# A change to a kernel

A Trainium2 kernel in raw Bass. Each change is traced through the code before it is run; then its result is given, and at the end why.

## The inputs

From the reference program:

~~~python
kernel_name = 'mk_early_fusion_d1_tok_img1024_r4_8daf4b'
~~~

The reference program's inputs, by name, type and shape:

~~~text
x: float32 [32, 3, 96, 96]
txt: float32 [32, 32, 256]
L0_tok_ln1_g: float32 [768]
L0_tok_ln1_b: float32 [768]
L0_tok_W_proj: float32 [768, 256]
L0_tok_b_proj: float32 [256]
L0_tok_ln2_g: float32 [256]
L0_tok_ln2_b: float32 [256]
L0_tok_cls_token: float32 [1, 1, 256]
L0_tok_pos_emb: float32 [1, 37, 256]
L0_attn_q_w: float32 [16, 64, 256]
L0_attn_q_b: float32 [16, 1, 64]
L0_attn_k_w: float32 [16, 64, 256]
L0_attn_k_b: float32 [16, 1, 64]
L0_attn_v_w: float32 [16, 64, 256]
L0_attn_v_b: float32 [16, 1, 64]
L0_attn_l_w: float32 [256, 1024]
L0_attn_l_b: float32 [1, 256]
L0_ffn_w_g: float32 [256, 8]
L0_ffn_c_fc: float32 [8, 256, 1024]
L0_ffn_c_proj: float32 [8, 1024, 256]
~~~

## The kernel

This version passes the check below. Parts that the changes do not touch are left out, as marked.

~~~python
from contextlib import ExitStack
import concourse.bass as bass
from concourse import mybir
F32 = mybir.dt.float32
F32R = mybir.dt.float32r
BF16 = mybir.dt.bfloat16
I32 = mybir.dt.int32
U32 = mybir.dt.uint32
ALU = mybir.AluOpType
ACT = mybir.ActivationFunctionType
AX = mybir.AxisListType.X
BATCH, SEQ, D = 32, 69, 256
NPATCH, NTXT, PD = 36, 32, 768
HEADS, HD = 16, 64
NEXP, FF, TOPK = 8, 1024, 2
TOKENS = BATCH * SEQ
CAP = TOPK * 5 * TOKENS // (4 * NEXP)
# ... lines 18 to 23 left out
PAIRS = HEADS // 2
PT = BATCH * NPATCH // 128
# ... lines 26 to 29 left out
NOW = 3
BPG = 4
GROUPS = BATCH // BPG
GT = BPG * SEQ
TPG = 3
TR = GT // TPG
TILES = GROUPS * TPG
NQKV = 3 * PAIRS
UNITS = 2 * BPG
BANKS = 4
# ... lines 40 to 47 left out
XT = 6
XR = 128
# ... lines 50 to 53 left out
CHOICES = TOPK * NEXP
PARTS = 2
SPOTS = NEXP * PARTS * XT
PICKS = 11
PLACED = 4
SPREAD = 4
# ... lines 60 to 88 left out
PATCH_RUNS = [patch_runs(p) for p in range(PT)]
def moved(p, last):
    return 16 * sum(len(PATCH_RUNS[i]) for i in range(p, last + 1, 4))
# ... lines 92 to 94 left out
class Step:
    def __init__(self, i, k=None, span=1):
        self.i, self.k, self.span = i, k, span
    def of(self, f):
        if self.k is None:
            return f(self.i)
        return self.k * (f(self.i + self.span) - f(self.i)) + f(self.i)
# ... lines 102 to 118 left out
def bank_uses():
    last = GROUPS - 1
# ... lines 121 to 123 left out
    order += [("slide", last, 0), ("ytr", last, 0), ("ytr", last, 1), ("logit", last, 0), ("rank", last, 0),
              ("table", last, 0)]
    return {use: (n % BANKS, n // BANKS + 1) for n, use in enumerate(order)}
def unit_uses(m):
# ... lines 128 to 146 left out
    if g >= 1 and not more and u == 5:
        uses += [("table", g - 1, 0)]
# ... lines 149 to 154 left out
    if g >= 2 and u == 3:
        uses += [("table", g - 2, 0)]
# ... lines 157 to 161 left out
def program(nc, patches, txt, ln1_g, ln1_b, w_proj, b_proj, ln2_g, ln2_b, cls, pos,
            w_qkv, b_qkv, w_l, b_l, w_g, c_fc, c_proj, ident_in, id_parts, out):
    USE = bank_uses()
    x2_dram = nc.dram_tensor("token_rows", (TOKENS, ROW), F32, kind="Internal").ap()
    ctx = ExitStack()
    with ctx:
# ... lines 168 to 179 left out
        held = sb("held", [128, TILES * D])
        rows = held[0:TR, :].rearrange("p (t d) -> p t d", d=D)
        xg = [held[0:XR, i * XT * ROW:(i + 1) * XT * ROW].rearrange("p (t n) -> p t n", n=ROW) for i in range(2)]
        ids = sb("ids", [TR, TILES, 1], I32)
        parts_of = sb("parts_of", [TR, TILES, PARTS])
# ... lines 185 to 191 left out
        sign = sb("sign", [TR, TOPK, NEXP])
# ... lines 193 to 200 left out
        best = sb("best", [TR, TOPK, TPG])
        first = sb("first", [TR, TOPK, TPG])
# ... lines 203 to 205 left out
        prob = sb("prob", [TR, TOPK, TPG])
        part = sb("part", [TR, TOPK, TPG, NEXP])
        chosen = sb("chosen", [TR, TPG, TOPK, NEXP])
# ... lines 209 to 211 left out
        place = sb("place", [TR, TPG * TOPK])
        reached = sb("reached", [TR, TPG * TOPK, XT + 1])
        tile_no = sb("tile_no", [TR, TPG * TOPK])
        row_no = sb("row_no", [TR, TPG * TOPK])
        in_row = sb("in_row", [TR, TPG * TOPK, XR], BF16)
        in_tile = sb("in_tile", [TR, TPG * TOPK, XT])
        tile_id = sb("tile_id", [TR, TPG * TOPK, PARTS, XT])
        in_spot = sb("in_spot", [TR, TPG * TOPK, NEXP, PARTS * XT], BF16)
        table = sb("table", [XR, TOPK * NEXP, PARTS, XT])
        token = sb("token", [XR, TOPK * NEXP, XT])
# ... lines 222 to 228 left out
        wl_hi = sb("wl_hi", [128, PAIRS, D], F32R, bmem)
        wl_lo = sb("wl_lo", [128, PAIRS, D], F32R, bmem)
        qkv = [sb(f"qkv{i}", [128, 3, GT], F32, bmem) for i in range(RING)]
        with ExitStack() as rmem:
            raw0 = sb("raw0", [128, PAIRS * D + KP * D + 3 * PD], F32, rmem)
        ctx1 = [sb(f"ctx1_{i}", [128, PAIRS, GT], F32R, bmem) for i in range(2)]
# ... lines 235 to 249 left out
        ctx0 = [sb(f"ctx0_{i}", [128, PAIRS, GT], F32R, bmem) for i in range(2)]
# ... lines 251 to 287 left out
        wl_raw = flat0[:, 0:PAIRS * D].rearrange("p (k n) -> p k n", k=PAIRS)
        at = PAIRS * D
# ... lines 290 to 295 left out
        with ExitStack() as smem:
# ... lines 297 to 308 left out
            late_b = raw1[:, at:at + XT + 1].bitcast(BF16).rearrange("p (n t) -> p n t", n=PARTS)
# ... lines 310 to 338 left out
        s_const, s_wp, s_gain, s_bp, s_small, s_wll, s_pos, s_ident, s_class, s_text = (
            sem(n) for n in ("s_const", "s_wp", "s_gain", "s_bp", "s_small", "s_wll", "s_pos", "s_ident", "s_class", "s_text"))
# ... lines 341 to 349 left out
        s_wp_hi, s_wp_lo, s_wq_hi, s_wq_lo, s_wq_lo2, s_wl_hi, s_wl_lo, s_gb, s_cs, s_sums = (
            sem(n) for n in ("s_wp_hi", "s_wp_lo", "s_wq_hi", "s_wq_lo", "s_wq_lo2", "s_wl_hi", "s_wl_lo", "s_gb", "s_cs", "s_sums"))
        s_full = [sem(f"s_full{i}") for i in range(BANKS)]
        s_free = [sem(f"s_free{i}") for i in range(BANKS)]
# ... lines 354 to 362 left out
        s_reach, s_in_row, s_spread, s_blank, s_parts = (
            sem(n) for n in ("s_reach", "s_in_row", "s_spread", "s_blank", "s_parts"))
# ... lines 365 to 374 left out
        def use(kind, step, shift, c):
            bank = USE[(kind, step.i + shift, c)][0]
            return bank, lambda i: USE[(kind, i + shift, c)][1]
# ... lines 378 to 382 left out
        def _(sp):
            def load_patch(i):
                sp.dma_start(patch[i], patches[i]).then_inc(s_patch[i], 16)
            def load_wq(n):
                w = slice(n * PIECE, (n + 1) * PIECE)
                sp.dma_start(wq_raw[:, :, w], w_qkv.rearrange("(k p) n -> p k n", p=128)[:, :, w]).then_inc(s_wql[n], 16)
            def move_rows(i):
                if i % 2:
                    sp.wait_ge(s_zrow, i // 2 + 1)
                else:
                    sp.wait_ge(s_zmul, i + 1)
                for n, m, t, r in PATCH_RUNS[i]:
                    sp.dma_start(rows[r:r + m, t, :], z_row[i % 4][n:n + m, :]).then_inc(s_rows[i % 4], 16)
# ... lines 396 to 402 left out
            sp.dma_start(bp_sb[0:3, :], b_proj.broadcast_to([3, D])).then_inc(s_bp, 16)
            sp.dma_start(g2_sb[:, :], ln2_g.broadcast_to([128, D])).then_inc(s_small, 16)
            load_patch(2)
            load_wq(0)
            load_patch(3)
            load_wq(1)
            load_patch(4)
            load_wq(2)
            for b in range(BPG):
                t, r = divmod(b * SEQ, TR)
                sp.dma_start(every[r:r + 1, t, :, :], cls.unsqueeze(1).broadcast_to([1, GROUPS, D])).then_inc(s_class, 16)
            txt_seq = txt.rearrange("(g b) s d -> b s g d", b=BPG)
# ... lines 415 to 434 stand in the diff
            move_rows(PT - 1)
            out_tile = out.rearrange("(t p) d -> p t d", p=TR)
            def store_h(g):
                sp.wait_ge(s_h2, g + 1)
                sp.dma_start(out_tile[:, g * TPG:(g + 1) * TPG, :], h2[:, :, :]).then_inc(s_h2_out, 16)
            for g in range(GROUPS - 1):
                store_h(g)
            def load_fc(e):
# ... lines 443 to 445 left out
            bank, n = USE[("qkv", ALL - 3, 1)]
            sp.wait_ge(s_full[bank], n)
            load_fc(slice(0, 1))
            load_pj(slice(0, 1))
# ... lines 450 to 463 left out
        def _(pool):
# ... lines 465 to 477 left out
            pool.iota(carry[:, :], pattern=[[CAP - 1, TOPK], [0, NEXP]], base=0, channel_multiplier=0,
# ... lines 479 to 481 left out
            pool.iota(sign[:, :, :], pattern=[[-2, TOPK], [0, NEXP]], base=1, channel_multiplier=0,
# ... lines 483 to 489 left out
            pool.memset(table[:, :, :, :], 0.0).then_inc(s_masks, 1)
            pool.iota(ids[:, :, :], pattern=[[TR, TILES], [0, 1]], base=0, channel_multiplier=1).then_inc(s_masks, 1)
# ... lines 492 to 500 left out
            def root_patches(i):
# ... lines 502 to 510 left out
                pool.tensor_copy(a_six[i % 4][:, :, 0:3:2], a_mv[i % 4][:, 0:2].unsqueeze(2).broadcast_to([128, 2, 2]))\
                    .then_inc(s_a_std, 1)
                pool.wait_ge(s_a_std, STD * i + 3)
                pool.tensor_tensor(a_six[i % 4][:, :, 1], a_mv[i % 4][:, 0:2], f32(a_six[i % 4][:, :, 0]), ALU.subtract)\
                    .then_inc(s_a_std, 1)
            def root_rows(i):
# ... lines 517 to 519 left out
                if p:
                    pool.wait_ge(s_z_rs, rooted(i) - 1)
                    pool.tensor_scalar(z_nm[:, :], z_mv[p][:, 0:1], z_rs[p][:, 0:1], -1.0, ALU.mult, ALU.mult).then_inc(s_z_rs, 1)
            def scale_odd(i):
                z = z_row[i % 4][:, :]
                pool.wait_ge(s_zmul, i + 1)
                pool.tensor_tensor(z, z, g2_sb[:, :], ALU.mult).then_inc(s_zrow, 1)
            def low_wq(n):
                w = slice(n * PIECE, (n + 1) * PIECE)
                pool.wait_ge(s_wq_hi, n + 1)
                pool.tensor_tensor(wq_lo[:, 0, w], wq_raw[:, 0, w], f32(wq_hi[:, 0, w]), ALU.subtract).then_inc(s_wq_lo, 1)
            def rows_here(last):
                for p in range(4):
                    pool.wait_ge(s_rows[p], moved(p, last))
# ... lines 534 to 539 left out
                pool.dma_start(pos_in[r:r + m, t, :], pos[n:n + m, :]).then_inc(s_pos, 16)
            root_patches(0)
            for _, n, r, t, m in SHIFT_RUNS:
                pool.dma_start(pos_sb[r:r + m, t, :], ln2_b.broadcast_to([m, D])).then_inc(s_pos, 16)
            root_patches(1)
            pool.wait_ge(s_small, 16)
            for i in range(PT):
                root_rows(i)
                if i + 2 < PT:
# ... lines 549 to 559 stand in the diff
                    pool.wait_ge(s_text, 16 * len(TEXT_RUNS))
                    rows_here(1)
                    add_positions(Step(0), 0)
                if i == 5:
                    root_in(Step(0), 0)
            for n in range(NOW - 1, 4):
                low_wq(n)
            rows_here(2)
            pool.wait_ge(s_texts, 16 * len(TEXT_RUNS))
            add_positions(Step(0), 1)
            low_wq(4)
            def root_mid(st, shift):
# ... lines 572 to 575 left out
                t = slice(g * TPG, (g + 1) * TPG) if st.k is None else bass.ds(g * TPG, TPG)
                pool.tensor_copy(sent[:, :, D:D + 1].bitcast(I32), ids[:, t, :]).then_inc(s_ids, 1)
            def weigh(st, shift):
# ... lines 579 to 581 left out
                pool.tensor_tensor(gap[:, :], best[:, 1, :], best[:, 0, :], ALU.subtract).then_inc(s_gap, 1)
                wait(pool, s_egap, st, lambda i: i + shift + 1)
                pool.tensor_tensor(denom[:, :], e_gap[:, :], minus1[0:TR, :], ALU.subtract).then_inc(s_prob, 1)
# ... lines 585 to 587 left out
                pool.tensor_tensor(prob[:, 1, :], prob[:, 0, :], e_gap[:, :], ALU.mult).then_inc(s_prob, 1)
                before(3)
                for k in range(TOPK):
                    pool.tensor_tensor(part[:, k, :, :], chosen[:, :, k, :],
                                       prob[:, k, :].unsqueeze(2).broadcast_to([TR, TPG, NEXP]), ALU.mult).then_inc(s_prob, 1)
# ... lines 593 to 600 left out
            def spread(st, shift):
                def before(n):
                    wait(pool, s_spread, st, lambda i: SPREAD * (i + shift) + n)
                g = st.of(lambda i: i + shift)
                t = slice(g * TPG, (g + 1) * TPG) if st.k is None else bass.ds(g * TPG, TPG)
                wait(pool, s_reach, st, lambda i: i + shift + 1)
                pool.tensor_tensor(in_tile[:, :, :], reached[:, :, 0:XT], reached[:, :, 1:XT + 1], ALU.subtract)\
                    .then_inc(s_spread, 1)
                before(1)
                for n in range(PARTS):
                    pool.tensor_tensor(tile_id[:, :, n, :].rearrange("p (t k) s -> p t k s", k=TOPK),
                                       in_tile[:, :, :].rearrange("p (t k) s -> p t k s", k=TOPK),
                                       parts_of[:, t, n:n + 1].unsqueeze(3).broadcast_to([TR, TPG, TOPK, XT]), ALU.mult)\
                        .then_inc(s_spread, 1)
                before(3)
# ... lines 616 to 621 stand in the diff
                                   tile_id[:, :, :, :].rearrange("p c n s -> p c (n s)").unsqueeze(2)
                                   .broadcast_to([TR, TPG * TOPK, NEXP, PARTS * XT]), ALU.mult).then_inc(s_spread, 1)
            def root_last():
                last = GROUPS - 1
                pool.wait_ge(s_m_ln, 3 * last + 2)
                pool.tensor_tensor(fall[:, :], m_mv[:, :, 0], minus1[0:TR, :], ALU.mult).then_inc(s_fall, 1)
                pool.wait_ge(s_sent, 16 * last)
                root(m_rs[:, :], Step(GROUPS), s_m_ln, lambda i: 3 * i, s_m_rs)
                pool.wait_ge(s_fall, 1)
                pool.wait_ge(s_m_rs, GROUPS)
                pool.tensor_tensor(fall[:, :], fall[:, :], m_rs[:, :], ALU.mult).then_inc(s_fall, 1)
                pool.tensor_copy(sent[:, :, D:D + 1].bitcast(I32), ids[:, last * TPG:TILES, :]).then_inc(s_ids, 1)
            def weigh_last():
                last = GROUPS - 1
                pool.wait_ge(s_pick, PICKS * last + 7)
                pool.tensor_tensor(gap[:, :], best[:, 1, :], best[:, 0, :], ALU.subtract).then_inc(s_share, 1)
                pool.wait_ge(s_share, 1)
                pool.tensor_tensor(gap[:, :], gap[:, :], m_rs[:, :], ALU.mult).then_inc(s_gap, 1)
# ... lines 640 to 644 left out
                pool.tensor_tensor(part[:, 1, :, :], chosen[:, :, 1, :],
                                   e_gap[:, :].unsqueeze(2).broadcast_to([TR, TPG, NEXP]), ALU.mult).then_inc(s_prob, 1)
                pool.wait_ge(s_prob, 6 * last + 1)
                pool.tensor_tensor(part[:, 0, :, :], part[:, 1, :, :], chosen[:, :, 0, :], ALU.add).then_inc(s_prob, 1)
                pool.wait_ge(s_prob, 6 * last + 2)
                pool.wait_ge(s_denom, 2)
                pool.tensor_tensor(sent[:, :, D + 1:], part[:, 0, :, :],
                                   prob[:, 0, :].unsqueeze(2).broadcast_to([TR, TPG, NEXP]), ALU.mult).then_inc(s_prob, 1)
# ... lines 653 to 670 left out
            def stage_b(g):
                if g >= 2:
                    spread(Step(g), -2)
                if g + 1 < GROUPS:
                    root_in(Step(g), 1)
                if g == 0:
                    low_wq(5)
                    rows_here(PT - 1)
                if g + 2 < GROUPS:
                    add_positions(Step(g), 2)
                if g == 0:
                    pool.wait_ge(s_masks, 13)
                    pool.wait_ge(s_parts, 16)
# ... lines 684 to 688 left out
                    store_x2(Step(g), -1)
            for g in range(GROUPS):
                stage_b(g)
            spread(Step(GROUPS), -2)
            fetch_soon()
            root_last()
            weigh_last()
            pool.wait_ge(s_prob, 6 * (GROUPS - 1) + 3)
# ... lines 697 to 703 stand in the diff
                    pool.memset(xg[p][:, :, D:D + 1].bitcast(I32), FAR).then_inc(s_blank, 1)
                wait(pool, s_blank, st, lambda i: i + shift + 1)
                wait_apart(pool, s_found_ix, st, lambda i: i + shift + 1)
                for t, n in list(enumerate(SIZES))[SOON if st.k is None and st.i + shift == 0 else 0:]:
                    pool.indirect_dma_start(xg[p][0:n, t, :], None, x2_dram,
                                            bass.IndirectOffsetOnAxis(ap=found_ix[p][0:n, t:t + 1].bitcast(U32), axis=0),
                                            bounds_check=TOKENS - 1, oob_is_err=False).then_inc(s_xg[p][t * 2 // XT], 16)
            pool.wait_ge(s_sent, 16 * (GROUPS - 1))
# ... lines 712 to 729 left out
        def _(act):
            def high_patches(i):
# ... lines 732 to 734 left out
                for h in range(2):
                    act.activation(pT_hi[i % 2][:, 3 * h:3 * h + 3, :],
                                   pair[i % 2][:, h, 0:384].rearrange("p (k n) -> p k n", k=3), ACT.Copy).then_inc(s_pT_hi, 1)
            def put_stats(i):
# ... lines 739 to 741 left out
                act.activation(stat_row[i % 2][:, :], vt_ps[0:6, 0:128], ACT.Copy).then_inc(s_stat, 1)
            def scale_rows(i):
# ... lines 744 to 750 left out
                else:
                    act.wait_ge(s_z1, i // 2 + 1)
                    act.activation(z, z, ACT.Copy, scale=z_rs[p][:, 0:1]).then_inc(s_zmul, 1)
# ... lines 754 to 757 left out
            def high_wq(n):
                w = slice(n * PIECE, (n + 1) * PIECE)
                act.wait_ge(s_wql[n], 16)
                act.activation(wq_hi[:, :, w], wq_raw[:, :, w], ACT.Copy).then_inc(s_wq_hi, 1)
            def put_qkv(m, j):
                bank, nth = USE[("qkv", m, j)]
                act.wait_ge(s_full[bank], nth)
                c = 3 * (m % UNITS) + j
                act.activation(qkv[m % RING][:, j, :], shared[bank][:, 0:GT], ACT.Identity,
                               bias=bq_sb[:, c:c + 1]).then_inc(s_free[bank], 1)
            def put_xT(st, shift, blocks=range(KD)):
                for c in blocks:
                    bank, nth = use("xt", st, shift, c)
                    wait(act, s_full[bank], st, nth)
                    act.activation(xT_hi[(st.i + shift) % 2][:, c, :], shared[bank][:, 0:GT], ACT.Copy).then_inc(s_xT_hi, 1)
# ... lines 773 to 777 left out
            def put_ctx(st, u):
                wait(act, s_ctx, st, lambda i: UNITS * i + u + 1)
                act.activation(ctx_hi[st.i % 2][:, u, :], ct_ps[:, 0:GT], ACT.Copy).then_inc(s_c_hi, 1)
            def put_y(st, shift, blocks=range(KD)):
                for c in blocks:
                    bank, nth = use("proj", st, shift, c)
                    wait(act, s_full[bank], st, nth)
                    act.activation(yT[:, c, :], shared[bank][:, 0:GT], ACT.Identity,
                                   bias=bl_sb[:, c:c + 1]).then_inc(s_free[bank], 1)
# ... lines 787 to 789 left out
            def put_x2T(st, shift):
                for c in range(KD):
                    bank, nth = use("x2t", st, shift, c)
                    wait(act, s_full[bank], st, nth)
                    act.activation(x2T[:, c, :], shared[bank][:, 0:GT], ACT.Copy).then_inc(s_free[bank], 1)
# ... lines 795 to 797 left out
            for k in range(KP):
                act.activation(wp_hi[:, k, :], wp_raw[:, k, :], ACT.Copy, scale=g1_sb[:, k:k + 1]).then_inc(s_wp_hi, 1)
            for i in range(PT):
                if i + 1 < PT:
                    high_patches(i + 1)
                put_stats(i)
                if i == PT - 1:
                    put_xT(Step(0), 0)
                if i >= 1:
                    scale_rows(i - 1)
                if i + PBUF < PT:
# ... lines 809 to 826 stand in the diff
                    put_qkv(m, j)
# ... lines 828 to 833 stand in the diff
                    bank, nth = USE[("ytr", GROUPS - 1, n)]
                    copied = act.activation(h2[:, a:b, :], shared[bank][0:TR, 0:(b - a) * D].rearrange("p (t d) -> p t d", d=D),
                                            ACT.Copy).then_inc(s_free[bank], 1)
                bank, nth = USE[("ytr", GROUPS - 1, 0)]
                act.wait_ge(s_free[bank], nth)
                bank, nth = USE[("ytr", GROUPS - 1, 1)]
                act.wait_ge(s_free[bank], nth)
                act.sem_inc(s_h2, 1)
            def split_fc(st, shift, q):
                wait(act, s_fcl, st, lambda i: 16 * (i + shift + 1))
                wait(act, s_mid, st, lambda i: KF * (i + shift))
                w = slice(q * FF // 4, (q + 1) * FF // 4)
                act.activation(fc_hi[:, :, w], raw_fc[:, :, w], ACT.Copy).then_inc(s_fc_hi, 1)
            def split_pj(st, q):
                wait(act, s_pjl, st, lambda i: 16 * (i + 1))
                wait(act, s_y, st, lambda i: XT * i)
                w = slice(q * KF // 4, (q + 1) * KF // 4)
                act.activation(pj_hi[:, w, :], raw_pj[:, w, :], ACT.Copy).then_inc(s_pj_hi, 1)
            def put_first(h, c):
                a, b = HALVES[h]
                act.wait_ge(s_xe, KD * h + c + 1)
                act.activation(xe_hi[:, c, a:b], (vt_ps, ct_ps)[c][:, 0:b - a], ACT.Copy).then_inc(s_xe_hi, 1)
            def unit(m):
# ... lines 857 to 869 left out
                    put_x2T(Step(g), -1)
                if m + LEAD < ALL:
                    put_qkv(m + LEAD, 0)
                    put_qkv(m + LEAD, 1)
                if m == ALL - 2:
                    for q in range(4):
                        split_fc(Step(0), 0, q)
                if m + 1 < ALL:
# ... lines 878 to 883 stand in the diff
                unit(m)
            act.activation(warm[:, :], plus_half[:, :], ACT.Gelu)
            split_pj(Step(0), 0)
            put_ctx(Step(GROUPS - 1), UNITS - 1)
            split_pj(Step(0), 1)
            put_y(Step(GROUPS), -1)
            put_first(0, 0)
            put_first(0, 1)
# ... lines 892 to 896 left out
            def put_xe(st, shift, pieces=range(2 * KD)):
                for n in pieces:
# ... lines 899 to 902 left out
                    act.activation(xe_hi[:, c, a:b], bank[:, 0:b - a], ACT.Copy).then_inc(s_xe_hi, 1)
            def first_gelu(f):
# ... lines 905 to 909 left out
                act.activation(act_hi[:, f, 0:KEPT], act_e[f % STAGED][:, :], ACT.Copy).then_inc(s_half_hi, 1)
# ... lines 911 to 921 left out
            def stage_d(st):
# ... lines 923 to 933 left out
                for n, part in enumerate((act_hi, act_lo)):
                    copied = act.activation(act_short[:, :, n, 0:SHORT], f32(part[:, :, CAP - SHORT:CAP]), ACT.Copy)
# ... lines 936 to 945 left out
                act.activation(y_low[:, :], y_banks[at][64:64 + SHORT, 0:D], ACT.Copy).then_inc(s_y_low, 1)
            sweep(act, stage_d, NEXP, 1, 1, 2)
        @block.vector
        def _(dve):
# ... lines 950 to 961 left out
            def low_patches(i):
                for h in range(2):
                    dve.wait_ge(s_pT_hi, 2 * i + h + 1)
                    dve.tensor_tensor(pT_lo[i % 2][:, 3 * h:3 * h + 3, :],
                                      pair[i % 2][:, h, 0:384].rearrange("p (k n) -> p k n", k=3),
                                      f32(pT_hi[i % 2][:, 3 * h:3 * h + 3, :]), ALU.subtract).then_inc(s_pT_lo, 1)
            def norm_z(i):
# ... lines 969 to 977 left out
                dve.scalar_tensor_tensor(z_rs[p][:, :], a_var[i % 4][:, :], EPS, z_mv[p][:, 1:2], ALU.mult, ALU.add).then_inc(s_z_ln, 1)
                if p == 0:
# ... lines 980 to 982 left out
                    dve.scalar_tensor_tensor(z_row[i % 4][:, :], lone[p][:, 0:D], z_mv[p][:, 0:1], g2_sb[:, :], ALU.subtract, ALU.mult)\
# ... lines 984 to 1001 left out
            def low_wl(h):
                dve.wait_ge(s_wl_hi, h + 1)
                w = slice(h * PAIRS // 2, (h + 1) * PAIRS // 2)
                dve.tensor_tensor(wl_lo[:, w, :], wl_raw[:, w, :], f32(wl_hi[:, w, :]), ALU.subtract).then_inc(s_wl_lo, 1)
            def norm_in_end(st, shift):
                src = rows_of(st, shift)
                wait(dve, s_n_rs, st, lambda i: i + shift + 1)
                for t in range(TPG):
                    done = dve.tensor_scalar(xn[:, t, :], src[t], n_mv[:, t, 0:1], n_rs[:, t:t + 1],
                                             ALU.subtract, ALU.mult)
                done.then_inc(s_xn, 1)
            def low_xT(st, shift):
                for c in range(KD):
                    bank, nth = use("xt", st, shift, c)
                    wait(dve, s_xT_hi, st, lambda i: KD * (i + shift) + c + 1)
                    dve.tensor_tensor(xT_lo[(st.i + shift) % 2][:, c, :], shared[bank][:, 0:GT],
                                      f32(xT_hi[(st.i + shift) % 2][:, c, :]), ALU.subtract)\
                        .then_inc(s_xT_lo, 1)
                    dve.wait_ge(s_xT_lo, st.of(lambda i: KD * (i + shift) + c + 1))
                    dve.sem_inc(s_free[bank], 1)
            def take_max(st, u):
# ... lines 1023 to 1029 left out
                dve.tensor_tensor(ex, sc, tp.unsqueeze(3).broadcast_to([SEQ, 2, BPG, SEQ]), ALU.subtract)\
# ... lines 1031 to 1036 left out
            def weigh_values(st, u):
# ... lines 1038 to 1040 left out
                zi = zinv[:, :].rearrange("s (e q) -> s q e", e=2).unsqueeze(3).broadcast_to([SEQ, BPG, 2, HD])
                dve.tensor_tensor(vals[u % 2][:, :, :].rearrange("s (q e) d -> s q e d", e=2),
                                  vt_ps[0:SEQ, :].rearrange("s (q e d) -> s q e d", e=2, d=HD), zi, ALU.mult)\
                    .then_inc(s_val, 1)
            def low_ctx(st, u):
                wait(dve, s_c_hi, st, lambda i: UNITS * i + u + 1)
                dve.tensor_tensor(ctx_lo[st.i % 2][:, u, :], ct_ps[:, 0:GT], f32(ctx_hi[st.i % 2][:, u, :]), ALU.subtract).then_inc(s_c_lo, 1)
            def middle_gates():
                bank, nth = USE[("mean", 0, 0)]
                dve.wait_ge(s_full[bank], nth)
                dve.tensor_tensor(wg_mid[:, :, :], wg_sb[:, :, :],
                                  shared[bank][:, 0:NEXP].unsqueeze(1).broadcast_to([128, KD, NEXP]), ALU.subtract)\
                    .then_inc(s_free[bank], 1)
            def norm_last():
                last = GROUPS - 1
                for n, tiles in enumerate((range(1), range(1, TPG))):
                    bank, nth = USE[("ytr", last, n)]
# ... lines 1058 to 1062 left out
                dve.wait_ge(s_m_ln, 3 * last + 1)
# ... lines 1064 to 1066 left out
                dve.wait_ge(s_m_ln, 3 * last + 2)
# ... lines 1068 to 1073 left out
            def residual(st, shift):
                g = st.of(lambda i: i + shift)
                parts = ((0, 1), (1, TPG))
                for n, (a, b) in enumerate(parts):
# ... lines 1078 to 1080 left out
                    dve.tensor_tensor(h2[:, a:b, :], shared[bank][0:TR, 0:(b - a) * D].rearrange("p (t d) -> p t d", d=D),
                                      src, ALU.add).then_inc(s_free[bank], 1)
            def norm_mid(st, shift):
                for n in range(2):
                    bank, nth = use("ytr", st, shift, n)
                    wait(dve, s_free[bank], st, nth)
# ... lines 1087 to 1096 left out
            def norm_mid_end(st, shift):
                wait(dve, s_m_rs, st, lambda i: i + shift + 1)
                wait(dve, s_h2, st, lambda i: i + shift + 1)
                for t in range(TPG):
                    done = dve.tensor_scalar(sent[:, t, 0:D], h2[:, t, :], m_mv[:, t, 0:1], m_rs[:, t:t + 1],
                                             ALU.subtract, ALU.mult)
                done.then_inc(s_x2, 1)
            def put_logits(st, shift):
# ... lines 1105 to 1108 left out
                dve.tensor_copy(logits[:, :, :], shared[bank][0:TR, 0:TPG * NEXP].rearrange("p (t e) -> p t e", e=NEXP))\
                    .then_inc(s_free[bank], 1)
            def pick(st, shift, k):
                at = 6 * k
                src = (logits, rest)[k][:, :, :]
                if k == 0:
                    wait(dve, s_prob, st, lambda i: 6 * (i + shift))
                    wait(dve, s_spread, st, lambda i: SPREAD * (i + shift))
                def before(n):
                    wait(dve, s_pick, st, lambda i: PICKS * (i + shift) + n)
                def wide(ap):
                    return ap.unsqueeze(2).broadcast_to([TR, TPG, NEXP])
                if k == 0:
                    bank, nth = use("logit", st, shift, 0)
                    wait(dve, s_free[bank], st, nth)
# ... lines 1124 to 1129 left out
                dve.scalar_tensor_tensor(cand[:, :, :], is_top[:, :, :], -float(NEXP), expert[:, :, :], ALU.mult, ALU.add)\
# ... lines 1131 to 1134 left out
                dve.scalar_tensor_tensor(chosen[:, :, k, :], expert[:, :, :], -float(NEXP), wide(first[:, k, :]),
                                         ALU.add, ALU.is_equal).then_inc(s_pick, 1)
                before(at + 5)
                if k == 0:
                    dve.scalar_tensor_tensor(rest[:, :, :], chosen[:, :, 0, :], -3.0e38, logits[:, :, :], ALU.mult, ALU.add)\
                        .then_inc(s_pick, 1)
                else:
                    dve.tensor_tensor(chosen_b[:, :, :], chosen[:, :, :, :].rearrange("p t k e -> p t (k e)"),
                                      sign[:, :, :].rearrange("p k e -> p (k e)").unsqueeze(1)
                                      .broadcast_to([TR, TPG, CHOICES]), ALU.mult).then_inc(s_chosen, 1)
            def take_counts(st, shift):
                bank, nth = use("rank", st, shift, 0)
                wait(dve, s_full[bank], st, nth)
                dve.tensor_tensor(rank[:, :, :], shared[bank][0:TR, 0:TPG * CHOICES].rearrange("p (t c) -> p t c", c=CHOICES),
                                  carry[0:TR, :].unsqueeze(1).broadcast_to([TR, TPG, CHOICES]), ALU.add).then_inc(s_rank, 1)
                wait(dve, s_rank, st, lambda i: i + shift + 1)
                dve.tensor_tensor(carry[:, :], carry[:, :], shared[bank][0:XR, TPG * CHOICES:(TPG + 1) * CHOICES], ALU.add)\
                    .then_inc(s_free[bank], 1)
            def put_place(st, shift):
                every_choice = [TR, TPG * TOPK, XT + 1]
# ... lines 1155 to 1157 left out
                dve.tensor_tensor(rank[:, :, :], rank[:, :, :], chosen[:, :, :, :].rearrange("p t k e -> p t (k e)"), ALU.mult)\
# ... lines 1159 to 1163 left out
                wait(dve, s_spread, st, lambda i: SPREAD * (i + shift))
                dve.tensor_tensor(reached[:, :, :], place[:, :].unsqueeze(2).broadcast_to(every_choice),
                                  begins[:, :].unsqueeze(1).broadcast_to(every_choice), ALU.is_ge).then_inc(s_reach, 1)
            def put_row(st, shift):
                bank, nth = use("rank", st, shift, 0)
                def before(n):
                    wait(dve, s_place, st, lambda i: PLACED * (i + shift) + n)
                wait(dve, s_reach, st, lambda i: i + shift + 1)
                dve.tensor_reduce(tile_no[:, :], reached[:, :, 0:XT], AX, ALU.add).then_inc(s_place, 1)
                before(3)
                dve.scalar_tensor_tensor(row_no[:, :], tile_no[:, :], -float(XR), place[:, :], ALU.mult, ALU.add)\
                    .then_inc(s_place, 1)
                before(4)
# ... lines 1177 to 1182 stand in the diff
                flat = table[:, :, :, :].rearrange("p c n s -> p (c n s)")
                dve.tensor_tensor(flat, flat, shared[bank][0:XR, 0:TOPK * SPOTS], ALU.add).then_inc(s_free[bank], 1)
            def low_wq(n):
                w = slice(n * PIECE, (n + 1) * PIECE)
                dve.wait_ge(s_wq_hi, n + 1)
                dve.tensor_tensor(wq_lo[:, 1, w], wq_raw[:, 1, w], f32(wq_hi[:, 1, w]), ALU.subtract).then_inc(s_wq_lo2, 1)
            def low_fc(st, shift, q):
                wait(dve, s_fc_hi, st, lambda i: 4 * (i + shift) + q + 1)
                w = slice(q * FF // 4, (q + 1) * FF // 4)
                dve.tensor_tensor(fc_lo[:, :, w], raw_fc[:, :, w], f32(fc_hi[:, :, w]), ALU.subtract).then_inc(s_fc_lo, 1)
            def low_pj(st, q):
                wait(dve, s_pj_hi, st, lambda i: 4 * i + q + 1)
                w = slice(q * KF // 4, (q + 1) * KF // 4)
                dve.tensor_tensor(pj_lo[:, w, :], raw_pj[:, w, :], f32(pj_hi[:, w, :]), ALU.subtract).then_inc(s_pj_lo, 1)
            def carry_over():
                bank, nth = USE[("rank", GROUPS - 2, 0)]
                dve.wait_ge(s_free[bank], nth)
                dve.tensor_copy(known[:, :], carry[:, 0:1]).then_inc(s_carried, 1)
                dve.tensor_scalar(slide[:, :], carry[:, 0:1], -1.0, float(CAP - KEPT), ALU.mult, ALU.add).then_inc(s_carried, 1)
# ... lines 1202 to 1207 left out
            def find_soon():
                bank, nth = USE[("table", GROUPS - 2, 0)]
                dve.wait_ge(s_free[bank], nth)
                for k, t in enumerate((0, SOON)):
                    dve.scalar_tensor_tensor(soon_tok[:, k, :], table[:, k * NEXP, 0, t:t + SOON], 128.0,
                                             table[:, k * NEXP, 1, t:t + SOON], ALU.mult, ALU.add).then_inc(s_soon, 1)
                dve.wait_ge(s_soon, 2)
                dve.scalar_tensor_tensor(soon_tok[:, 1, :], place_of[:, 0, 0:SOON], known[:, 0:1], soon_tok[:, 1, :],
                                         ALU.is_ge, ALU.mult).then_inc(s_soon, 1)
# ... lines 1217 to 1221 left out
            def ready_slide():
# ... lines 1223 to 1225 left out
                dve.tensor_copy(late_b[:, :, 0:XT], table[:, NEXP, :, :]).then_inc(s_slide, 1)
            def take_slid():
                bank, nth = USE[("slide", GROUPS - 1, 0)]
                dve.wait_ge(s_full[bank], nth)
                dve.tensor_copy(table[:, NEXP, :, SOON:], shared[bank][:, 0:PARTS * SOON].rearrange("p (n t) -> p n t", n=PARTS))\
                    .then_inc(s_free[bank], 1)
            def low_first(h):
                a, b = HALVES[h]
                for c in range(KD):
                    dve.wait_ge(s_xe_hi, KD * h + c + 1)
                    dve.tensor_tensor(xe_lo[:, c, a:b], (vt_ps, ct_ps)[c][:, 0:b - a], f32(xe_hi[:, c, a:b]), ALU.subtract)\
                        .then_inc(s_xe_lo, 1)
            def first_act(f):
                dve.wait_ge(s_half_hi, f + 1)
                dve.tensor_tensor(act_lo[:, f, 0:KEPT], act_e[f % STAGED][:, :], f32(act_hi[:, f, 0:KEPT]), ALU.subtract)\
# ... lines 1241 to 1245 left out
            dve.tensor_scalar(gain_bias[:, :, 0, :], b1_sb[:, :].unsqueeze(2).broadcast_to([128, KP, 3]), -1.0, None, ALU.mult)\
                .then_inc(s_gb, 1)
            dve.tensor_copy(gain_bias[:, :, 1, :], g1_sb[:, :].unsqueeze(2).broadcast_to([128, KP, 3])).then_inc(s_gb, 1)
            low_patches(0)
            for k in range(KP):
                dve.wait_ge(s_wp_hi, k + 1)
                dve.scalar_tensor_tensor(wp_lo[:, k, :], wp_raw[:, k, :], g1_sb[:, k:k + 1], f32(wp_hi[:, k, :]),
                                         ALU.mult, ALU.subtract).then_inc(s_wp_lo, 1)
# ... lines 1254 to 1256 left out
            dve.tensor_tensor(sums[:, :], lone[1][0:6, 0:D], bp_sb[:, :], ALU.subtract).then_inc(s_sums, 1)
            dve.wait_ge(s_sums, 1)
            dve.tensor_copy(sums_hi[:, :], sums[:, :]).then_inc(s_sums, 1)
            dve.wait_ge(s_sums, 2)
            dve.scalar_tensor_tensor(sums_six[:, :], f32(sums_hi[:, :]), is_low[:, 0:1], sums[:, :], ALU.mult, ALU.subtract)\
                .then_inc(s_sums, 1)
            for i in range(PT):
                if i + 1 < PT:
# ... lines 1265 to 1271 stand in the diff
                norm_z(i)
                if i == 5:
                    norm_in(Step(0), 0)
                if i == 6:
                    norm_in_end(Step(0), 0)
            low_wq(1)
            take_max(Step(0), 0)
            low_wq(2)
            def unit(m):
# ... lines 1281 to 1310 left out
                if m + NOW < 6:
                    low_wq(m + NOW)
# ... lines 1313 to 1340 left out
            last = Step(GROUPS)
            low_ctx(Step(GROUPS - 1), UNITS - 1)
            low_fc(Step(0), 0, 3)
            low_first(0)
            take_slid()
            norm_last()
            put_logits(last, -1)
            pick(last, -1, 0)
            pick(last, -1, 1)
# ... lines 1350 to 1355 stand in the diff
            wide = [XR, NEXP, XT]
            dve.tensor_tensor(second[:, :, :], place_of[:, :, :], carry[:, 0:NEXP].unsqueeze(2).broadcast_to(wide), ALU.is_ge)\
                .then_inc(s_found, 1)
            first_act(2)
            add_table(last, -1)
            bank, nth = USE[("table", GROUPS - 1, 0)]
            dve.wait_ge(s_free[bank], nth)
            dve.scalar_tensor_tensor(token[:, :, :], table[:, :, 0, :], 128.0, table[:, :, 1, :], ALU.mult, ALU.add)\
                .then_inc(s_found, 1)
            dve.wait_ge(s_found, 2)
            dve.tensor_tensor(second[:, :, :], second[:, :, :], token[:, NEXP:, :], ALU.mult).then_inc(s_found, 1)
# ... lines 1367 to 1370 left out
            dve.wait_ge(s_free[USE[("slide", GROUPS - 1, 0)][0]], USE[("slide", GROUPS - 1, 0)][1])
# ... lines 1372 to 1376 left out
            def low_xe(st, shift, c):
                for h in range(2):
# ... lines 1379 to 1381 left out
                    dve.tensor_tensor(xe_lo[:, c, a:b], (vt_ps, ct_ps)[h][:, 0:b - a], f32(xe_hi[:, c, a:b]), ALU.subtract)\
# ... lines 1383 to 1390 left out
            def stage_d(st):
# ... lines 1392 to 1396 left out
                def put_y(at):
# ... lines 1398 to 1407 left out
                    dve.tensor_scalar(yrow[p][0:n, t, :], src, w, None, ALU.mult).then_inc(s_yrow, 1)
# ... lines 1409 to 1412 left out
                w = slice(*HALVES[1]) if first else slice(0, CAP)
                for f in range(KF):
# ... lines 1415 to 1419 left out
                    dve.tensor_tensor(act_lo[:, f, w], act_f[f % 2][:, w], f32(act_hi[:, f, w]), ALU.subtract)\
# ... lines 1421 to 1446 left out
        def _(pe):
            def three(dst, terms, first=True, last=True):
                for n, (l_hi, l_lo, r_hi, r_lo) in enumerate(terms):
                    pe.matmul(dst, l_hi, r_hi, start=(first and n == 0), stop=False)
                    pe.matmul(dst, l_hi, r_lo, start=False, stop=False)
                    done = pe.matmul(dst, l_lo, r_hi, start=False, stop=(last and n == len(terms) - 1))
# ... lines 1453 to 1475 left out
            def project(i):
# ... lines 1477 to 1480 left out
                for k in range(KP):
                    if i == 0:
                        pe.wait_ge(s_wp_lo, k + 1)
                    three(lone[p][:, 0:D], [(pT_hi[p][:, k, :], pT_lo[p][:, k, :], wp_hi[:, k, :], wp_lo[:, k, :])],
                          first=k == 0, last=False)
# ... lines 1486 to 1489 left out
            def free(st, kind, shift, c):
                bank, nth = use(kind, st, shift, c)
                wait(pe, s_free[bank], st, lambda i: nth(i) - 1)
                return bank
            def taken(st, kind, shift, blocks):
                for bank in range(BANKS):
                    mine = [c for c in blocks if USE[(kind, st.i + shift, c)][0] == bank]
                    if mine:
                        wait(pe, s_free[bank], st, lambda i: USE[(kind, i + shift, mine[-1])][1])
# ... lines 1499 to 1506 left out
            def project_qkv(m, j):
# ... lines 1508 to 1514 left out
                if m == 0 and j < 2:
                    pe.wait_ge(*((s_zmul, PT - 1), (s_z1, PT // 2 + 1))[j])
                bank, nth = USE[("qkv", m, j)]
                if nth > 1:
                    pe.wait_ge(s_free[bank], nth - 1)
                w = slice((3 * u + j) * 128, (3 * u + j + 1) * 128)
# ... lines 1521 to 1523 left out
            def projected(m, blocks):
                for j in blocks:
                    bank, nth = USE[("qkv", m, j)]
                    pe.wait_ge(s_free[bank], nth)
# ... lines 1528 to 1535 left out
            def score(m):
# ... lines 1537 to 1539 left out
                for b in range(BPG):
                    s = slice(b * SEQ, (b + 1) * SEQ)
                    for e in range(2):
                        r = slice(HD * e, HD * (e + 1))
# ... lines 1544 to 1555 left out
            def project_out(g, c):
# ... lines 1557 to 1560 left out
                w = slice(c * 128, (c + 1) * 128)
                three(shared[bank][:, 0:GT], [(wl_hi[:, k, w], wl_lo[:, k, w], ctx_hi[g % 2][:, k, :], ctx_lo[g % 2][:, k, :])
                                              for k in range(PAIRS)]).then_inc(s_full[bank], 1)
            def project_last(pairs):
                g = GROUPS - 1
                for c in range(KD):
                    bank, nth = USE[("proj", g, c)]
                    w = slice(c * 128, (c + 1) * 128)
# ... lines 1569 to 1575 left out
                    done = three(shared[bank][:, 0:GT], [(wl_hi[:, k, w], wl_lo[:, k, w], ctx_hi[g % 2][:, k, :],
                                                          ctx_lo[g % 2][:, k, :]) for k in pairs],
                                 first=False, last=pairs[-1] == PAIRS - 1)
                    if pairs[-1] == PAIRS - 1:
# ... lines 1580 to 1586 left out
            def spare(n):
                for _ in range(n):
                    pe.matmul(pair[0][:, 0, 0:D], wl_hi[:, 0, 0:128], wl_hi[:, 0, :], start=True, stop=True)
# ... lines 1590 to 1625 left out
            def tabulate(st, shift):
                wait(pe, s_in_row, st, lambda i: i + shift + 1)
                wait(pe, s_spread, st, lambda i: SPREAD * (i + shift + 1))
                bank = free(st, "table", shift, 0)
                for k in range(TOPK):
                    for t in range(TPG):
                        c = t * TOPK + k
                        done = pe.matmul(shared[bank][0:XR, k * SPOTS:(k + 1) * SPOTS], in_row[:, c, :],
                                         in_spot[:, c, :, :].rearrange("p e s -> p (e s)"), start=(t == 0), stop=(t == TPG - 1))
# ... lines 1635 to 1643 left out
            for i in range(PT):
                if i >= 1:
                    if i + 1 < PT:
                        turn_patches(i + 1)
                    turn_stats(i)
                if i == PT - 1:
# ... lines 1650 to 1703 left out
            last = Step(GROUPS)
# ... lines 1705 to 1722 left out
            def multiply(st, at, blocks):
                t = ORDER[at]
                r = slice(t * XR, t * XR + SIZES[t])
                return three(y_banks[at][0:SIZES[t], 0:D],
                             [(act_hi[:, f, r], act_lo[:, f, r], pj_hi[:, f, :], pj_lo[:, f, :]) for f in blocks],
                             first=blocks[0] == 0, last=blocks[-1] == KF - 1)
# ... lines 1729 to 1737 left out
            def expand(f, h, at=None):
                a, b = HALVES[h]
                w = slice(f * 128, (f + 1) * 128)
# ... lines 1741 to 1747 left out
            def slide_over():
                bank = free(Step(GROUPS - 1), "slide", 0, 0)
                pe.wait_ge(s_slide, 2)
                for d in range(TURNS):
                    done = pe.matmul(shared[bank][:, 0:PARTS * SOON].rearrange("p (n t) -> p n t", n=PARTS), turn_b[:, d, :],
# ... lines 1753 to 1774 left out
            for bank in range(BANKS):
                pe.wait_ge(s_free[bank], max(nth for at, nth in USE.values() if at == bank))
# ... lines 1777 to 1855 left out
~~~

## The check

Each version is built for the chip and then run in the instruction-level simulator with its race detector on. The run must end, and the outputs must be finite and agree with the reference within bounds. A version can fail by a data race, a semaphore race, a deadlock, NaN or inf, wrong values, a read of memory that it has not written, or a refusal by the build. The simulator fills memory that was never written with NaN and refuses most reads of bytes that still belong to an earlier tile.

## Change 1, to the kernel above

~~~diff
--- before.py
+++ after.py
@@ -415,20 +415,20 @@
             def load_text(run, groups, done):
                 b, n, r, t, m = run
                 sp.dma_start(every[r:r + m, t, groups, :], txt_seq[b, n:n + m, groups, :]).then_inc(done, 16)
-            load_wq(3)
             for run in TEXT_RUNS:
                 load_text(run, slice(0, 1), s_text)
-            load_wq(4)
             move_rows(0)
-            load_wq(5)
             move_rows(1)
             load_text(TEXT_RUNS[0], slice(1, GROUPS), s_texts)
             load_text(TEXT_RUNS[1], slice(1, GROUPS), s_texts)
             move_rows(2)
+            load_wq(3)
             move_rows(3)
-            move_rows(4)
             for run in TEXT_RUNS[2:]:
                 load_text(run, slice(1, GROUPS), s_texts)
+            move_rows(4)
+            load_wq(4)
+            load_wq(5)
             for i in range(5, PT - 1):
                 move_rows(i)
             sp.dma_start(parts_of[:, :, :], id_parts).then_inc(s_parts, 16)
@@ -549,11 +549,11 @@
                     root_patches(i + 2)
                 if i >= 2 and i % 2 == 0:
                     scale_odd(i - 1)
-                if i in (1, 3):
-                    low_wq(i // 2)
-                if i == 2:
+                if i == 0:
                     pool.wait_ge(s_pos, 16 * (len(POS_RUNS) + len(SHIFT_RUNS)))
                     pool.tensor_tensor(pos_sb[:, :, :], pos_sb[:, :, :], pos_in[:, :, :], ALU.add).then_inc(s_summed, 1)
+                if i in (6, 7):
+                    low_wq(i - 6)
                 if i == 4:
                     pool.wait_ge(s_summed, 1)
                     pool.wait_ge(s_class, 16 * BPG)
@@ -616,6 +616,16 @@
                 if st.i + shift >= 1:
                     bank, nth = use("table", st, shift - 1, 0)
                     wait(pool, s_free[bank], st, nth)
+                pool.tensor_tensor(in_spot[:, :, :, :],
+                                   chosen[:, :, :, :].rearrange("p t k e -> p (t k) e").unsqueeze(3)
+                                   .broadcast_to([TR, TPG * TOPK, NEXP, PARTS * XT]),
+                                   tile_id[:, :, :, :].rearrange("p c n s -> p c (n s)").unsqueeze(2)
+                                   .broadcast_to([TR, TPG * TOPK, NEXP, PARTS * XT]), ALU.mult).then_inc(s_spread, 1)
+            def spread_last():
+                last = GROUPS - 1
+                bank, nth = USE[("table", last - 1, 0)]
+                pool.wait_ge(s_free[bank], nth)
+                pool.wait_ge(s_spread, SPREAD * last + 3)
                 pool.tensor_tensor(in_spot[:, :, :, :],
                                    chosen[:, :, :, :].rearrange("p t k e -> p (t k) e").unsqueeze(3)
                                    .broadcast_to([TR, TPG * TOPK, NEXP, PARTS * XT]),
@@ -697,7 +707,7 @@
             pool.wait_ge(s_ids, GROUPS)
             pool.wait_ge(s_x2, GROUPS)
             pool.dma_start(x2_dram[TOKENS - GT:, :].rearrange("(p t) d -> p t d", p=TR), sent[:, :, :]).then_inc(s_last, 16)
-            spread(Step(GROUPS), -1)
+            spread_last()
             def fetch(st, shift):
                 p = (st.i + shift) % 2
                 if st.k is not None or st.i + shift > 0:
@@ -809,18 +819,14 @@
                     load_patch(i + PBUF)
                 if i < NOW:
                     high_wq(i)
-                if NOW < i <= 6:
-                    high_wq(i - 1)
+                if i == 5:
+                    high_wq(3)
                 if i == 5:
                     act.dma_start(bq_sb[:, :], b_qkv).then_inc(s_const, 16)
                     act.dma_start(bl_sb[:, :], b_l).then_inc(s_const, 16)
                     act.dma_start(wg_sb[:, :, :], w_g.rearrange("(k p) n -> p k n", p=128)).then_inc(s_const, 16)
-                if i == 4:
+                if i == 6:
                     act.dma_start(wl_raw, w_l.rearrange("(k p) n -> p k n", p=128)).then_inc(s_wll, 16)
-                if i >= PT - 2:
-                    act.wait_ge(s_wll, 16)
-                    w = slice((i - PT + 2) * 4, (i - PT + 3) * 4)
-                    act.activation(wl_hi[:, w, :], wl_raw[:, w, :], ACT.Copy).then_inc(s_wl_hi, 1)
             act.wait_ge(s_const, 48)
             for m in range(LEAD):
                 for j in range(3):
@@ -828,6 +834,11 @@
                 if m == 0:
                     scale_rows(PT - 1)
             put_exp(Step(-1), UNITS - 1)
+            high_wq(4)
+            def high_wl(h):
+                act.wait_ge(s_wll, 16)
+                w = slice(h * PAIRS // 2, (h + 1) * PAIRS // 2)
+                act.activation(wl_hi[:, w, :], wl_raw[:, w, :], ACT.Copy).then_inc(s_wl_hi, 1)
             def take_rows():
                 act.wait_ge(s_m_ln, 3 * (GROUPS - 1) + 1)
                 for n, (a, b) in enumerate(((0, 1), (1, TPG))):
@@ -878,6 +889,10 @@
                     put_exp(Step(g), u)
                 if m + LEAD < ALL:
                     put_qkv(m + LEAD, 2)
+                if m == 0:
+                    high_wq(5)
+                if m in (1, 2):
+                    high_wl(m - 1)
                 if g >= 1 and more and u == 6:
                     put_gap(Step(g), -1)
             for m in range(ALL):
@@ -1177,6 +1192,19 @@
                 dve.tensor_tensor(in_row[:, :, :], row_no[:, :].unsqueeze(2).broadcast_to([TR, TPG * TOPK, XR]),
                                   spot[:, :].unsqueeze(1).broadcast_to([TR, TPG * TOPK, XR]), ALU.is_equal).then_inc(s_in_row, 1)
                 wait(dve, s_free[bank], st, nth)
+            def tiles_last():
+                last = GROUPS - 1
+                t = slice(last * TPG, TILES)
+                dve.wait_ge(s_reach, GROUPS)
+                dve.wait_ge(s_parts, 16)
+                dve.tensor_tensor(in_tile[:, :, :], reached[:, :, 0:XT], reached[:, :, 1:XT + 1], ALU.subtract)\
+                    .then_inc(s_spread, 1)
+                dve.wait_ge(s_spread, SPREAD * last + 1)
+                for n in range(PARTS):
+                    dve.tensor_tensor(tile_id[:, :, n, :].rearrange("p (t k) s -> p t k s", k=TOPK),
+                                      in_tile[:, :, :].rearrange("p (t k) s -> p t k s", k=TOPK),
+                                      parts_of[:, t, n:n + 1].unsqueeze(3).broadcast_to([TR, TPG, TOPK, XT]), ALU.mult)\
+                        .then_inc(s_spread, 1)
             def add_table(st, shift):
                 bank, nth = use("table", st, shift, 0)
                 wait(dve, s_full[bank], st, nth)
@@ -1265,7 +1293,7 @@
                     low_patches(i + 1)
                 if i + 2 < PT:
                     norm_patches(i + 2)
-                if i == 1:
+                if i == 3:
                     low_wq(0)
                 if i == PT - 1:
                     low_xT(Step(0), 0)
@@ -1350,6 +1378,7 @@
             share_last()
             take_counts(last, -1)
             put_place(last, -1)
+            tiles_last()
             put_row(last, -1)
             first_act(0)
             first_act(1)
~~~

### Trace

1. Hunks in order.
- SP loads: `load_wq(3..5)` move behind `move_rows(2)` and `move_rows(4)`; the text runs `[2:]` go ahead of `move_rows(4)`. Touches wq_raw, every, s_wql[n], s_texts.
- Pool prologue: the pos add moves from i==2 to i==0; `low_wq(0)`, `low_wq(1)` move from i=1,3 to i=6,7. Touches pos_sb, s_summed, wq_lo, s_wq_lo.
- Pool: new `spread_last`, writing only in_spot, with waits on s_free and s_spread; it replaces `spread(Step(GROUPS), -1)`.
- ACT: `high_wq(3)` at i==5, `high_wq(4)` after the LEAD puts, `high_wq(5)` in unit 0; the wl_raw DMA moves to i==6; wl_hi is made in units 1 and 2.
- DVE: new `tiles_last` (in_tile, tile_id, s_spread) called between `put_place` and `put_row`; `low_wq(0)` moves from i==1 to i==3.

2. SP order. Sizes: PT = 32*36/128 = 9, GROUPS = 8, TILES = 24. Can ACT wait for a piece that SP cannot issue? `load_wq(3)` follows `move_rows(2)`, so SP needs s_zmul >= 1, s_zrow >= 1, s_zmul >= 3. ACT runs `scale_rows(2)` at i=3, and Pool runs `scale_odd(1)` at i=2. ACT asks for piece 3 at i==5, after `scale_rows(4)`. Nothing circular there. `load_wq(4)` follows `move_rows(3)` (s_zrow >= 2, `scale_odd(3)` at Pool i=4) and `move_rows(4)` (s_zmul >= 5, ACT i=5). Before `scale_odd(3)`, Pool waits only on roots, the pos sum and s_zmul. ACT asks for piece 4 only after its loop.

3. Text and rows. At i=4 Pool waits for s_text, issued before `move_rows(0)`, and `rows_here(1)`. Group 0 holds 144 patch rows, so patches 0 and 1 suffice. After its loop Pool waits for s_texts: all such runs are issued after `move_rows(3)`, which needs only Pool i=4. Each run still adds 16, so the total is unchanged. Each z_row slot of i%4 is reused after its move; slot 0 at i=8 needs `move_rows(4)`, which needs only s_zmul >= 5. Closed.

4. wq counts. s_wq_hi rises in the order 0,1,2 (`i < NOW`), 3 (i==5), 4, 5, so `wait_ge(s_wq_hi, n + 1)` still names piece n. Pool issues low pieces 0,1 at i=6,7, then `range(NOW - 1, 4)` = 2,3, then 4, then 5 in stage_b(0): each once and in order. DVE issues 0 at i=3, then 1, 2, then m+3 at m=0,1,2.

5. Can Pool's `low_wq(4)` block something that ACT needs before `high_wq(4)`? ACT first does `put_qkv` for m < LEAD, `scale_rows(8)` and `put_exp(Step(-1), UNITS - 1)`. The last needs `take_max(Step(0), 0)` on DVE, which stands after `low_wq(1)` and ahead of `low_wq(2)`. Unit 0's scores therefore need no piece past 1 on DVE's side, and Pool makes 0..3 ahead of its `low_wq(4)`. Roots for row 8 and `scale_odd(7)` are in Pool's loop, ahead. LEAD and the PE order are left out, but those DVE lines show piece 2 is not needed before the first scores.

6. `high_wq(5)` is at the end of ACT unit 0. DVE's `low_wq(5)` is in unit 2. Pool's `low_wq(5)` is in stage_b(0) behind `root_in(Step(0), 1)`. Blocks 3u+j in pieces of four: piece 5 is blocks 20..23, first needed by unit 6, and piece 4 (16..19) by unit 5. With the small LEAD that step 5 suggests, those projections come at about units 3 and 4, after both highs. No cycle in the printed lines.

7. wl_hi. `high_wl(h)` covers pairs 0..3 and 4..7, the same halves as the removed `(i - PT + 2) * 4` slices, so s_wl_hi still ends at 2. DVE's `low_wl(h)` waits for h + 1 and matches in halves. Its call is left out; a call in DVE unit 0 would be a hang risk, because ACT reaches `high_wl(0)` only at the end of unit 1. That is not shown. The first products with wl_hi are `project_out`, which consume ctx of a complete group. `spare` also reads wl_hi, and its calls are left out.

8. Does a later wl_raw read meet another tenant? wl_raw is floats 0..2047 of raw0, whose stack closes before ctx1_0 (8*276 = 2208 floats) is allocated, so the two overlap. If ctx1 is the odd-group pair, as its name suggests, its first write is after unit 8 and ACT's reads at units 1 and 2 are earlier, covered by DVE's wait for s_wl_hi in `low_wl` and ACT's later waits on DVE. The lines assigning ctx_hi and ctx_lo are left out, so the name alone supports this. The wq_raw pieces were already read by DVE at units 0..2 and by Pool in stage_b(0); the moved ACT reads precede those through s_wq_hi.

9. Pos add at i==0. Both the pos_in and pos_sb DMAs are issued by Pool before the loop, and the wait is for the full `16 * (len(POS_RUNS) + len(SHIFT_RUNS))`. The Trainium skill (DMA page) says the full count means all data landed. The readers come at i==4 behind s_summed >= 1.

10. s_spread in the tail. Pool's `spread(Step(GROUPS), -2)` brings it to 4*7 = 28. DVE adds 29, 30, 31, and Pool adds 32. Could DVE's increments mix with Pool's and satisfy a wait early? `put_place(last, -1)` waits for `SPREAD * (i + shift)` = 28 on DVE before writing reached, so all Pool increments up to 28 are complete before DVE's first. Pool waits for `SPREAD * last + 3` = 31 before its own. DVE's wait for 29 can be met only by its own in_tile. PE's `tabulate` waits for 32. Single order, no semaphore race.

11. Data in `tiles_last`. reached: `dve.wait_ge(s_reach, GROUPS)` orders the same-engine read, which the Trainium skill (VectorE page) says needs a semaphore. in_tile and tile_id were last read by Pool for group 6, covered by 28. in_tile to tile_id: covered by 29. parts_of: `wait_ge(s_parts, 16)` on DVE. The slice t = 21..23 lies inside 24. The two tile_id writes, n = 0 and 1, are disjoint.

12. Data in `spread_last`. chosen was written by DVE before the rank product in `put_place`, hence before s_spread 31. tile_id: 31. in_spot's earlier reader is PE's tabulate of group 6, covered by `s_free` of ("table", 6, 0), which exists (g = 7, u == 5) and equals the old `shift - 1` key. All four operations match the old ones, so values agree.

13. Legality and liveness. DVE operands are fp32 SBUF at partition 0 with at most three free dims, the rank of `[SEQ, BPG, 2, HD]` in `weigh_values`. `tiles_last` waits only on DVE's own increments and s_parts, so it adds no wait on Pool. `put_row` counts s_place, untouched.

14. Weighing. No printed line gives a failure. The residual risk is the unseen `low_wl` and `spare` call sites. The riskiest new access is DVE's write of in_tile and its increments of s_spread, closed by `wait(dve, s_spread, st, lambda i: SPREAD * (i + shift))` in `put_place` and by Pool's wait for 31. The forecast is a pass.

Verdict before the run: it passes the check (chance of passing: 84 in 100).

### Result

The version passed the check. It also gave the right result on a Trainium2 chip.

## Why change 1 passed

A near version deadlocked:

~~~text
DeadlockException: Deadlock detected!
simulate(): machine quiescent with 30 timeline(s) still parked — deadlock:
  core 0 I-1081: parked on SemWait { wait: SyncWait { sync_type: semaphore, id: 172, ant_name: Some("s_sub"), wait_mode: sem_ge_imm, wait_value: Some(5), wait_reg: None }, receive_overhead_ns: 8 }
  core 0 I-143: parked on SemWait { wait: SyncWait { sync_type: semaphore, id: 186, ant_name: Some("s_h2"), wait_mode: sem_ge_imm, wait_value: Some(1), wait_reg: None }, receive_overhead_ns: 0 }
[cut]
~~~

From that version to this one:

~~~diff
--- before.py
+++ after.py
@@ -890,4 +890,8 @@
                 if m + LEAD < ALL:
                     put_qkv(m + LEAD, 2)
+                if m == 0:
+                    high_wq(5)
+                if m in (1, 2):
+                    high_wl(m - 1)
                 if g >= 1 and more and u == 6:
                     put_gap(Step(g), -1)
~~~

The easiest place to break was the work moved out of the ACT prologue into the units. `low_wq` waits for `wait_ge(s_wq_hi, n + 1)`, so piece 5 needs s_wq_hi at 6, on DVE at m = 2 (`if m + NOW < 6`) and on Pool in `stage_b(0)`. `low_wl(h)` needs s_wl_hi at h + 1. The prologue now makes pieces 0 to 4 only and no half of wl_hi. What keeps the waits reachable is `if m == 0: high_wq(5)` and `if m in (1, 2): high_wl(m - 1)` in ACT's `unit`.

The near version lacks exactly these lines. There s_wq_hi stops at 5 and s_wl_hi at 0. Pool then stops before its later work for group 0, and DVE stops at `low_wq(5)` if not earlier. The message fits: I-143 is parked on s_h2 at 1, which fits the wait in SP's `store_h(0)` (DVE's `norm_mid_end` has a wait of the same value, but DVE stops before it), and h2 for group 0 is never finished. I-1081 is parked on s_sub at 5; the s_sub lines are left out, so it is likely another consequence. The printed part of the message shows no wait on s_wq_hi or s_wl_hi.

The deciding rule comes from the code: every wait value needs an increment that can be reached ahead of it. The tail change holds through the wait for 28 on s_spread in `put_place` and Pool's wait for 31.

The trace in hindsight. The forecast was right. Steps 4 to 6 decided the moved weight pieces: the six highs in order, and `high_wq(5)` at the end of ACT unit 0 against `low_wq(5)` in DVE unit 2. Steps 10 to 12 closed the tail.

Step 3 is false in "all such runs are issued after `move_rows(3)`": the runs for TEXT_RUNS[0] and TEXT_RUNS[1] are issued after `move_rows(1)`, and only `TEXT_RUNS[2:]` after `move_rows(3)`. Step 2 is false in "Pool waits only on roots, the pos sum and s_zmul": Pool also waits on s_small before its loop, which is harmless because SP issues that load before any `move_rows`.

Steps 5 and 6 leaned on an unprinted LEAD. Step 7 left the `low_wl` and `spare` call sites open, and step 8 took the ctx1 group from its name. The pass settles that none of these fails in the check. Step 14 named DVE's tail write as the riskiest new access and the unseen `low_wl` and `spare` call sites as the residual risk, while the near version broke in the moved highs.

To carry over. When conversions move out of a prologue into a unit loop, list every piece with its new producer call, and check that each consumer's wait value is reached by a call the producer can issue before it depends on that consumer.
